# A change to a kernel

A Trainium2 kernel in Tile for eight cores. Each change is traced through the code before it is run; then its result is given, and at the end why.

## The inputs

From the reference program:

~~~python
kernel_name = 'mk_seq_postln_d1_jaxref_r8_c03fac'
~~~

The reference program's inputs, by name, type and shape, before any split over the cores:

~~~text
L0_attn_x: bfloat16 [1, 2048, 128]
L0_attn_Wq: bfloat16 [128, 128]
L0_attn_Wk: bfloat16 [128, 128]
L0_attn_Wv: bfloat16 [128, 256]
L0_attn_Wg: bfloat16 [128, 256]
L0_attn_Wgk1: bfloat16 [128, 16]
L0_attn_Wgk2: bfloat16 [16, 128]
L0_attn_bgk2: bfloat16 [128]
L0_attn_Wo: bfloat16 [256, 128]
L0_attn_g_norm_weight: bfloat16 [64]
L0_ffn_Wr: bfloat16 [128, 8]
L0_ffn_br: bfloat16 [8]
L0_ffn_W1: bfloat16 [8, 128, 512]
L0_ffn_b1: bfloat16 [8, 512]
L0_ffn_W2: bfloat16 [8, 512, 128]
L0_ffn_b2: bfloat16 [8, 128]
~~~

## The kernel

This version passes the check below.

~~~python
from contextlib import ExitStack
import concourse.bass as bass
from concourse import mybir
from concourse.masks import make_identity
ACT = mybir.ActivationFunctionType
OP = mybir.AluOpType
BF = mybir.dt.bfloat16
F32 = mybir.dt.float32
U16 = mybir.dt.uint16
ET = mybir.EngineType
def input_shard_spec():
    return {"L0_attn_x": (None, ("core_a", "core_b", "hbm"), None)}
def kernel(tc, ins, outs):
    nc = tc.nc
    PE, DV, SC, GP, SY = nc.tensor, nc.vector, nc.scalar, nc.gpsimd, nc.sync
    x, out = ins["L0_attn_x"], outs[0]
    def sync_dep(frm, to, why):
        tc.add_manual_dep(frm.ins, to.ins.name, mybir.DependencyInfo(mybir.DependencyClass.Sync, mybir.DependencyReason.DATA), reason=why)
    with tc.sbuf_pool(name="sb", bufs=1) as sb, tc.sbuf_pool(name="wk", bufs=4) as wk, tc.psum_pool(name="psd", bufs=1) as psd, tc.psum_pool(name="ps", bufs=7) as psp:
        def T(shape, dt, name):
            return sb.tile(shape, dt, name=name)
        def PS(shape, dt=F32, name="p"):
            return psp.tile(shape, dt, name=name, tag="ps")
        SC.preload_act_table_set("natural_log_exp_and_others")
        xn = T([128, 2, 128], BF, "xn")
        SY.dma_start(out=xn[:], in_=x[0].rearrange("(p t) d -> p t d", t=2))
        wg1 = T([128, 16], BF, "wg1")
        SC.dma_start(out=wg1[:], in_=ins["L0_attn_Wgk1"][:, :])
        wg2 = T([17, 128], BF, "wg2")
        SY.dma_start(out=wg2[0:16, :], in_=ins["L0_attn_Wgk2"][:, :])
        SC.dma_start(out=wg2[16:17, :], in_=ins["L0_attn_bgk2"][:].unsqueeze(0))
        wkv = T([128, 384], BF, "wkv")
        SY.dma_start(out=wkv[:, 0:128], in_=ins["L0_attn_Wk"][:, :])
        SY.dma_start(out=wkv[:, 128:384], in_=ins["L0_attn_Wv"][:, :])
        wq = T([128, 128], BF, "wq")
        SY.dma_start(out=wq[:], in_=ins["L0_attn_Wq"][:, :])
        wg = T([128, 256], BF, "wg")
        SY.dma_start(out=wg[:], in_=ins["L0_attn_Wg"][:, :])
        wo = T([128, 2, 128], BF, "wo")
        SY.dma_start(out=wo[:], in_=ins["L0_attn_Wo"].rearrange("(j p) d -> p j d", p=128))
        w1 = T([128, 8, 512], BF, "w1")
        w2 = T([128, 8, 4, 128], BF, "w2")
        w1d = ins["L0_ffn_W1"].rearrange("e d h -> d e h")
        w2d = ins["L0_ffn_W2"].rearrange("e (p c) d -> p e c d", c=4)
        SY.dma_start(out=w1[:, 0:4], in_=w1d[:, 0:4])
        gw = T([128, 1], BF, "gw")
        for j in range(2):
            SY.dma_start(out=gw[64 * j:64 * j + 64, :], in_=ins["L0_attn_g_norm_weight"][:].unsqueeze(1))
        wr = T([128, 8], BF, "wr")
        SY.dma_start(out=wr[:], in_=ins["L0_ffn_Wr"][:, :])
        br = T([128, 8], BF, "br")
        SY.dma_start(out=br[:], in_=ins["L0_ffn_br"][:].unsqueeze(0).broadcast_to([128, 8]))
        b1 = T([128, 8, 4], BF, "b1")
        SY.dma_start(out=b1[:], in_=ins["L0_ffn_b1"].rearrange("e (p c) -> p e c", c=4))
        b2 = T([8, 128], BF, "b2")
        SY.dma_start(out=b2[:], in_=ins["L0_ffn_b2"][:, :])
        late = [SY.dma_start(out=w2[:, 0:4], in_=w2d[:, 0:4]),
                SY.dma_start(out=w2[:, 4:8], in_=w2d[:, 4:8]),
                SY.dma_start(out=w1[:, 4:8], in_=w1d[:, 4:8])]
        idb = T([128, 128], BF, "idb")
        U = T([128, 128], BF, "U")
        Cx = T([128, 144], BF, "Cx")
        woT = T([128, 2, 128], BF, "woT")
        xtp = T([128, 2, 128], BF, "xtp")
        nlst, lst = T([128, 128], BF, "nlst"), T([128, 128], BF, "lst")
        nones, ones = T([128, 128], BF, "nones"), T([128, 128], BF, "ones")
        r1 = T([17, 256], BF, "r1")
        hm = T([128, 4, 64], BF, "hm")
        cm = T([128, 8, 4, 16], BF, "cm")
        at = [T([128, 8, 4, 16], BF, f"at{t}") for t in range(2)]
        one1 = T([1, 128], F32, "one1")
        big = T([1, 16], F32, "big")
        lt8, st8 = T([8, 8], F32, "lt8"), T([8, 8], F32, "st8")
        eps, f40 = T([128, 1], F32, "eps"), T([128, 1], F32, "f40")
        bo = T([128, 128], BF, "bo")
        io8 = T([128, 8], F32, "io8")
        wos = T([128, 2, 144], BF, "wos")
        MA = T([128, 512], BF, "MA")
        MB = T([128, 4, 128], BF, "MB")
        MAk = MA[:, 0:256].rearrange("p (i j) -> p i j", i=4)
        zd = T([128, 512], BF, "zd")
        pdum = psd.tile([128, 512], F32, name="pdum")
        msgt = T([1, 128], F32, "msgt")
        msg = T([128, 64], BF, "msg")
        evt = T([8, 128], F32, "evt")
        every = T([128, 8, 64], BF, "every")
        def tril(m, op, val, pat, base=0, mul=1):
            GP.memset(m[:], val)
            GP.affine_select(out=m[:], in_=m[:], pattern=pat, compare_op=op, fill=0.0, base=base, channel_multiplier=mul)
        def warm(*ns):
            for n in ns:
                PE.matmul(pdum[:, 0:n], lhsT=zd[:, 0:128], rhs=zd[:, 0:n], start=True, stop=True)
        def exp16(o, i):
            SC.activation(o, i, ACT.Exp, scale=-1.0 / 16)
        def mb_cols(i):
            n = 16 * (i + 5)
            DV.tensor_tensor(MB[:, i, 0:n], U[:, 16 * i + 71:16 * i + 72].broadcast_to([128, n]), U[:, 0:n], OP.subtract)
        with tc.manual_schedule(engines={ET.PE, ET.Activation, ET.DVE, ET.Pool}):
            make_identity(nc, idb[:])
            tril(U, OP.is_ge, 1.0, [[1, 128]], mul=-1)
            GP.memset(r1[:], 1.0)
            exchange = ExitStack()
            cc = exchange.enter_context(tc.collective(replica_groups=[list(range(8))], shared_outs=[evt[:], every[:]], sems=2))
            tril(nlst, OP.is_gt, -1.0, [[-1, 128]])
            GP.memset(nones[:], -1.0)
            GP.memset(big[:, 0:8], 0.0)
            GP.memset(big[:, 8:16], 1.0e6)
            tril(lt8, OP.is_gt, 1.0, [[-1, 8]])
            tril(st8, OP.is_gt, 1.0, [[1, 8]], mul=-1)
            tril(lst, OP.is_gt, 1.0, [[-1, 128]])
            GP.memset(ones[:], 1.0)
            GP.memset(one1[:], 1.0)
            GP.memset(hm[:], 0.0)
            for h in range(4):
                GP.memset(hm[32 * h:32 * h + 32, h, :], 1.0)
            tril(cm, OP.is_ge, 1.0, [[16, 8], [0, 4], [1, 16]], mul=-1)
            GP.memset(eps[:], 1e-5)
            GP.memset(f40[:], 40.0)
            GP.memset(bo[:], 0.0)
            GP.memset(bo[0:64, 0:64], 1.0 / 64)
            GP.memset(bo[64:128, 64:128], 1.0 / 64)
            GP.tensor_scalar(Cx[:, 0:128], idb[:], -1.0 / 128, None, OP.add)
            GP.iota(io8[:], pattern=[[1, 8]], base=0, channel_multiplier=0, allow_small_or_imprecise_dtypes=True)
            pid = SC.partition_id()
            tri = T([8, 8], F32, "tri")
            bigr = T([1, 8], F32, "bigr")
            DV.memset(zd[:], 0.0)
            DV.memset(MA[:, 0:256], 0.0)
            DV.memset(MB[:], 0.0)
            for t in range(2):
                DV.memset(at[t][:], 0.0)
            for i in range(3):
                mb_cols(i)
            warm(512, 512, 512, 256)
            px = [PS([128, 128], BF, name=f"px{t}") for t in range(2)]
            for t in range(2):
                PE.transpose(px[t][:], xn[:, t, :], idb[:])
            warm(128, 128, 128, 64)
            xt = T([128, 128, 2], BF, "xt")
            xtf = xt[:].rearrange("d p t -> d (p t)")
            DV.tensor_copy(xt[:, :, 0], px[0][:])
            SC.copy(xt[:, :, 1], px[1][:])
            pr = [PS([16, 128], name=f"pr{b}") for b in range(2)]
            for b in range(2):
                PE.matmul(pr[b][:], lhsT=wg1[:], rhs=xtf[:, 128 * b:128 * b + 128], start=True, stop=True)
            warm(128, 128, 128, 64)
            mb_cols(3)
            DV.tensor_copy(MA[:, 384:512], U[:])
            DV.tensor_copy(r1[0:16, 0:128], pr[0][:])
            SC.copy(r1[0:16, 128:256], pr[1][:])
            pz = PS([128, 2, 128], name="pz")
            for b in range(2):
                PE.matmul(pz[:, b, :], lhsT=r1[:, 128 * b:128 * b + 128], rhs=wg2[:], start=True, stop=True)
            for i in range(4):
                n = 16 * (i + 1)
                DV.tensor_tensor(MAk[:, i, 0:n], U[:, 16 * i + 7:16 * i + 8].broadcast_to([128, n]), U[:, 0:n], OP.subtract)
            DV.tensor_tensor(MA[:, 256:384].rearrange("p (i j) -> p i j", i=8), U[:].rearrange("p (i j) -> p i j", i=8),
                             U[:, 7::16].unsqueeze(2).broadcast_to([128, 8, 16]), OP.subtract)
            za = T([128, 2, 128], F32, "za")
            zab = T([128, 2, 128], BF, "zab")
            zm = T([128, 2, 128], BF, "zm")
            SC.activation(tri[:], lt8[:], ACT.Copy, scale=st8[:, bass.ds(pid, 1)])
            SC.copy(bigr[:], big[:, bass.ds(8 - pid, 8)])
            SC.activation(za[:], pz[:], ACT.Abs)
            SC.activation(za[:], za[:], ACT.Exp, scale=-1.0)
            SC.activation(zab[:], za[:], ACT.Ln, bias=1.0)
            DV.tensor_scalar(zm[:], pz[:], -160.0, 0.0, OP.max, OP.min)
            pkv = [PS([128, 384], name=f"pkv{b}") for b in range(2)]
            kv = T([128, 2, 384], BF, "kv")
            for b in range(2):
                PE.matmul(pkv[b][:], lhsT=xtf[:, 128 * b:128 * b + 128], rhs=wkv[:], start=True, stop=True)
            DV.tensor_copy(kv[:, 0, :], pkv[0][:])
            prv = PS([128, 2, 128], name="prv")
            prv2 = PS([128, 128], name="prv2")
            def sums(src, l, o, last):
                kw = dict(start=False, stop=last, skip_group_check=True)
                PE.matmul(prv[:, 0, :], lhsT=l[:], rhs=src[:, 0, :], **kw)
                PE.matmul(prv[:, 1, :], lhsT=l[:], rhs=src[:, 1, :], **kw)
                PE.matmul(prv[:, 0, :], lhsT=o[:], rhs=src[:, 1, :], **kw)
            PE.matmul(prv[:].rearrange("p a b -> p (a b)"), lhsT=zd[:, 0:128], rhs=zd[:, 0:256], start=True, stop=True)
            pk = PS([128, 256], name="pk")
            PE.matmul(pk[:], lhsT=wkv[:, 0:128], rhs=xtf, start=True, stop=True)
            sums(zm, nlst, nones, False)
            PE.matmul(prv2[:], lhsT=nlst[:], rhs=zm[:, 0, :], start=True, stop=False)
            pq = PS([128, 256], name="pq")
            PE.matmul(pq[:], lhsT=wq[:], rhs=xtf, start=True, stop=True)
            sums(zab, lst, ones, True)
            PE.matmul(prv2[:], lhsT=lst[:], rhs=zab[:, 0, :], start=False, stop=True)
            sp = T([128, 2, 128], BF, "sp")
            DV.tensor_tensor(sp[:], zab[:], zm[:], OP.subtract)
            SC.copy(kv[:, 1, :], pkv[1][:])
            erv = T([128, 3, 128], BF, "erv")
            exp16(erv[:, 0:2, :], prv[:])
            kr = T([128, 3, 128], BF, "kr")
            kt = T([128, 256], BF, "kt")
            qs = T([128, 256], BF, "qs")
            SCL = 32.0 ** -0.5
            DV.tensor_copy(kt[:, 0:128], pk[:, 0:128])
            DV.tensor_scalar(qs[:, 0:128], pq[:, 0:128], SCL, None, OP.mult)
            def mm_M(t, part):
                p = PS([128, 512], name=f"pM{t}{part}")
                PE.matmul(p[:], lhsT=sp[:, t, :], rhs=(MB[:].rearrange("p a b -> p (a b)") if part else MA[:]), start=True, stop=True)
                return p
            pM00 = mm_M(0, 0)
            ptot = PS([1, 128], name="ptot")
            for b in range(2):
                PE.matmul(ptot[:], lhsT=ones[:, 0:1], rhs=sp[:, b, :], start=(b == 0), stop=(b == 1))
            DV.tensor_tensor(kr[:, 0:2, :], erv[:, 0:2, :], kv[:, :, 0:128], OP.mult)
            DV.tensor_copy(msgt[:], ptot[:])
            DV.tensor_copy(kt[:, 128:256], pk[:, 128:256])
            pM01 = mm_M(0, 1)
            pS = PS([128, 64], name="pS")
            for b in range(2):
                for h in range(4):
                    PE.matmul(pS[32 * h:32 * h + 32, :], lhsT=kr[:, b, 32 * h:32 * h + 32], rhs=kv[:, b, 128 + 64 * h:192 + 64 * h],
                              start=(b == 0), stop=(b == 1), tile_position=(0, 32 * h))
            DV.tensor_copy(msg[:], pS[:])
            DV.tensor_scalar(qs[:, 128:256], pq[:, 128:256], SCL, None, OP.mult)
            s0, s1 = cc.sems
            inc0 = cc.remote_dma_broadcast_einops(evt[:], msgt[:], remote_sem=s0, repeat="R p f -> S (R p) f")
            inc1 = cc.remote_dma_broadcast_einops(every[:], msg[:], remote_sem=s1, repeat="R p f -> S p R f")
            cc.wait_inc(s0, inc0, acquire=[evt[:]])
            cc.wait_inc(s1, inc1, acquire=[every[:]])
            exchange.close()
            eA = [T([128, 512], BF, f"eA{t}") for t in range(2)]
            eB = [T([128, 4, 128], BF, f"eB{t}") for t in range(2)]
            qh = [T([128, 8, 16], BF, f"qh{t}") for t in range(2)]
            qbd = [T([128, 8, 4, 16], BF, f"qbd{t}") for t in range(2)]
            khe = [T([128, 4, 64], BF, f"khe{t}") for t in range(2)]
            kho = [T([128, 4, 128], BF, f"kho{t}") for t in range(2)]
            stb = T([128, 4, 64], BF, "stb")
            qi = T([128, 128], BF, "qi")
            qc = T([128, 256], BF, "qc")
            po = [PS([128, 2, 128], name=f"po{t}") for t in range(2)]
            def ex(t, p0, p1):
                exp16(eA[t][:], p0[:])
                exp16(eB[t][:].rearrange("p a b -> p (a b)"), p1[:])
            def q_hat(t):
                DV.tensor_tensor(qh[t][:].rearrange("p a b -> p (a b)"), qs[:, 128 * t:128 * t + 128], eA[t][:, 256:384], OP.mult)
            def q_bd(t, eng):
                eng.tensor_tensor(qbd[t][:], qh[t][:].unsqueeze(2).broadcast_to([128, 8, 4, 16]), hm[:, :, 0:16].unsqueeze(1).broadcast_to([128, 8, 4, 16]), OP.mult)
            def k_hat(t):
                DV.tensor_tensor(khe[t][:], eA[t][:, 0:256].rearrange("p (i j) -> p i j", i=4), kt[:, 128 * t:128 * t + 64].unsqueeze(1).broadcast_to([128, 4, 64]), OP.mult)
                DV.tensor_tensor(kho[t][:], eB[t][:], kt[:, 128 * t:128 * t + 128].unsqueeze(1).broadcast_to([128, 4, 128]), OP.mult)
            def scores(t):
                p = PS([128, 8, 4, 16], name=f"pat{t}")
                PE.matmul(p[64:128, 0:4].rearrange("p a b c -> p (a b c)"), lhsT=zd[:, 0:64], rhs=zd[:, 0:256], start=True, stop=True)
                for i in range(4):
                    PE.matmul(p[0:64, i], lhsT=khe[t][:, i, :], rhs=qbd[t][:, i], start=True, stop=True)
                for i in range(4):
                    PE.matmul(p[:, 4 + i], lhsT=kho[t][:, i, :], rhs=qbd[t][:, 4 + i], start=True, stop=True)
                return p
            def select(t, pat):
                DV.copy_predicated(at[t][:], cm[:].bitcast(U16), pat[:])
            def half(t, b):
                return po[t][:].rearrange("p j (i B I b) -> p j i B I b", i=4, B=2, b=2)[:, :, :, b]
            def perm(ap):
                return ap.rearrange("p (a i b t) -> p t i a b", i=4, b=2, t=2)
            def intra(b):
                for t in range(2):
                    for h in range(4):
                        h0 = 64 * (h % 2)
                        PE.matmul(half(t, b)[h0:h0 + 64, h // 2], lhsT=kv[:, b, 128 + 64 * h:192 + 64 * h],
                                  rhs=at[b][:, :, h, :].rearrange("p I (i b t) -> p t i I b", i=4, b=2)[:, t], start=False, stop=False, skip_group_check=True)
            ex(0, pM00, pM01)
            exp16(erv[:, 2, :], prv2[:])
            pM10 = mm_M(1, 0)
            pM11 = mm_M(1, 1)
            ex(1, pM10, pM11)
            pg = PS([128, 2, 2, 128], name="pg")
            for j in range(2):
                for t in range(2):
                    PE.matmul(pg[:, t, j, :], lhsT=wg[:, 128 * j:128 * j + 128], rhs=perm(xtf)[:, t], start=True, stop=True)
            pg = pg[:].rearrange("p t j n -> p t (j n)")
            for t in range(2):
                PE.matmul(po[t][:].rearrange("p a b -> p (a b)"), lhsT=zd[:, 0:128], rhs=zd[:, 0:256], start=True, stop=True)
            q_hat(0)
            k_hat(0)
            q_bd(0, DV)
            GP.tensor_tensor(kr[:, 2, :], erv[:, 2, :], kv[:, 0, 0:128], OP.mult)
            warm(256, 256)
            q_hat(1)
            q_bd(1, DV)
            k_hat(1)
            pw = PS([128, 8], name="pw")
            PE.matmul(pw[:], lhsT=one1[:], rhs=bigr[:], start=True, stop=False)
            PE.matmul(pw[:], lhsT=evt[:], rhs=tri[:], start=False, stop=True)
            GP.tensor_tensor(qi[:], qs[:, 128:256], eA[1][:, 384:512], OP.mult)
            GP.tensor_tensor(qc[:, 0:128], qs[:, 0:128], eA[0][:, 384:512], OP.mult)
            pats0 = scores(0)
            pwo = PS([128, 264], name="pwo")
            for j in range(2):
                PE.matmul(pwo[:, 128 * j:128 * j + 128], lhsT=wo[:, j, :], rhs=idb[:], start=True, stop=True)
            PE.matmul(pwo[:, 256:264], lhsT=Cx[:, 0:128], rhs=wr[:], start=True, stop=True)
            pP = PS([128, 64], name="pP")
            for h in range(4):
                PE.matmul(pP[32 * h:32 * h + 32, :], lhsT=kr[:, 2, 32 * h:32 * h + 32], rhs=kv[:, 0, 128 + 64 * h:192 + 64 * h],
                          start=True, stop=True, tile_position=(0, 32 * h))
            pats1 = scores(1)
            got = PE.matmul(pdum[0:64, 0:64], lhsT=every[:, 7, :], rhs=every[:, 0, :], start=True, stop=True)
            ws = T([128, 8], F32, "ws")
            NDG = 6
            dg = T([128, NDG, 128], BF, "dg")
            wev = T([128, 8 - NDG, 64], BF, "wev")
            sP = T([128, 64], BF, "sP")
            sg = T([128, 2, 256], F32, "sg")
            sgb = T([128, 2, 256], BF, "sgb")
            gt = T([128, 2, 256], BF, "gt")
            SC.activation(sg[:], pg, ACT.Relu, bias=f40[:])
            exp16(ws[:], pw[:])
            SC.activation(sg[:], sg[:], ACT.Exp, scale=-1.0, bias=f40[:])
            SC.copy(sP[:], pP[:])
            for s in range(NDG, 8):
                SC.activation(wev[:, s - NDG, :], every[:, s, :], ACT.Copy, scale=ws[:, s:s + 1])
            SC.activation(sg[:], sg[:], ACT.Ln, bias=1.0)
            SC.activation(sgb[:], sg[:], ACT.Exp, scale=-1.0)
            GP.affine_select(out=dg[:], in_=ws[:, 0:NDG].unsqueeze(2).broadcast_to([128, NDG, 128]), pattern=[[0, NDG], [-1, 128]], compare_op=OP.is_equal, fill=0.0, base=0, channel_multiplier=1)
            GP.tensor_tensor(stb[:], sP[:].unsqueeze(1).broadcast_to([128, 4, 64]), hm[:], OP.mult)
            GP.tensor_tensor(qc[:, 128:256], qi[:], eA[0][:, 511:512].broadcast_to([128, 128]), OP.mult)
            select(0, pats0)
            warm(256)
            psi = PS([128, 64], name="psi")
            for s in range(8):
                if s < NDG:
                    PE.matmul(psi[:], lhsT=dg[:, s, :], rhs=every[:, s, :], start=(s == 0), stop=False)
                else:
                    PE.matmul(psi[:], lhsT=idb[:], rhs=wev[:, s - NDG, :], start=False, stop=(s == 7))
            intra(0)
            sin = T([128, 4, 64], BF, "sin")
            select(1, pats1)
            DV.tensor_tensor(sin[:], psi[:].unsqueeze(1).broadcast_to([128, 4, 64]), hm[:], OP.mult)
            for t in range(2):
                for j in range(2):
                    PE.matmul(half(t, 1)[:, j], lhsT=stb[:, 2 * j:2 * j + 2, :].rearrange("p a b -> p (a b)"), rhs=perm(qi[:])[:, t], start=False, stop=False, skip_group_check=True)
            intra(1)
            DV.tensor_copy(woT[:].rearrange("p j k -> p (j k)"), pwo[:, 0:256])
            DV.tensor_copy(Cx[:, 128:136], pwo[:, 256:264])
            DV.tensor_tensor(Cx[:, 136:144], pwo[:, 256:264], Cx[:, 128:136], OP.subtract)
            for t in range(2):
                for j in range(2):
                    PE.matmul(po[t][:, j, :], lhsT=sin[:, 2 * j:2 * j + 2, :].rearrange("p a b -> p (a b)"), rhs=perm(qc[:])[:, t], start=False, stop=True, skip_group_check=True)
            pwc = PS([128, 2, 136], name="pwc")
            for j in range(2):
                PE.matmul(pwc[:, j, :], lhsT=woT[:, j, :], rhs=Cx[:, 0:136], start=True, stop=True)
                PE.matmul(pwc[:, j, 128:136], lhsT=woT[:, j, :], rhs=Cx[:, 136:144], start=False, stop=True, skip_group_check=True)
            DV.tensor_tensor(gt[:], sgb[:], pg, OP.mult)
            DV.tensor_scalar(wos[:, :, 0:136], pwc[:], gw[:], None, OP.mult)
            GP.tensor_copy(xtp[:].rearrange("d t (i a b) -> d t i a b", i=4, b=2), xt[:].rearrange("d (a i b) t -> d t i a b", i=4, b=2))
            for d in late:
                sync_dep(d, got, "weights behind the state exchange")
            WIDE = ((0, 1), (1, 1), (3, 1), (4, 1), (5, 1), (7, 1))
            nb1 = T([128, 8, 4], F32, "nb1")
            b1z = T([128, 2 * len(WIDE), 8], BF, "b1z")
            GP.tensor_scalar(nb1[:], b1[:], -1.0, None, OP.mult)
            GP.memset(b1z[:], 0.0)
            for k, (e, c2) in enumerate(WIDE):
                GP.tensor_copy(b1z[:, 2 * k:2 * k + 2, e], b1[:, e, 2 * c2:2 * c2 + 2])
            gtt = gt[:].rearrange("p t (j n) -> p t j n", j=2)
            sq = [T([128, 2, 128], BF, f"sq{t}") for t in range(2)]
            og = [T([128, 2, 128], BF, f"og{t}") for t in range(2)]
            of = [T([128, 2, 128], BF, f"of{t}") for t in range(2)]
            rl = [T([128, 256], F32, f"rl{t}") for t in range(2)]
            rs = [T([128, 2, 128], BF, f"rs{t}") for t in range(2)]
            pms = [PS([128, 256], name=f"pms{t}") for t in range(2)]
            pa = [PS([128, 144], name=f"pa{t}") for t in range(2)]
            px1 = [PS([128, 128], BF, name=f"px1{t}") for t in range(2)]
            x1 = T([128, 2, 128], F32, "x1")
            x1n = T([128, 2, 128], BF, "x1n")
            x1b = T([128, 2, 128], BF, "x1b")
            sqj = T([128, 2, 128], BF, "sqj")
            ss = T([128, 2], F32, "ss")
            rr = T([128, 2], F32, "rr")
            scr = T([128, 2, 8], F32, "scr")
            mx = T([128, 2, 8], F32, "mx")
            ix = T([128, 2, 8], mybir.dt.uint32, "ix")
            ww = T([128, 2], F32, "ww")
            ed = T([128, 2], F32, "ed")
            we = T([128, 2, 8], F32, "we")
            wt2 = T([128, 2, 8], F32, "wt2")
            web = T([128, 2, 8], BF, "web")
            wtb = T([8, 2, 128], BF, "wtb")
            acc = T([128, 2, 128], F32, "acc")
            bb = T([128, 2, 128], F32, "bb")
            cen = T([128, 2, 128], F32, "cen")
            b2c = T([8, 128], BF, "b2c")
            fin = T([128, 256], BF, "fin")
            st62 = T([128, 2, 6], F32, "st62")
            mv2 = T([128, 2, 2], F32, "mv2")
            rr2 = T([128, 2], F32, "rr2")
            hb, py, ph, ty = [None] * 8, [None] * 8, {}, {}
            psc = pdum[:, 0:16].rearrange("p (t e) -> p t e", t=2)
            pwt = pdum[0:8, 0:256].rearrange("p (t n) -> p t n", t=2)
            pbc = pdum[0:8, 256:384]
            pbb = pdum[:, 256:512].rearrange("p (t d) -> p t d", t=2)
            def w1p(e, c2):
                if hb[e] is None:
                    hb[e] = wk.tile([128, 4, 256], BF, name="hb")
                p = ph[e, c2] = PS([128, 2, 256], name="ph")
                for k2 in range(2):
                    PE.matmul(p[:, k2, :], lhsT=w1[:, e, 2 * c2 + k2::4], rhs=x1bf, start=True, stop=True)
            def ev_act(e, c2, ks=(0, 1)):
                for k2 in ks:
                    c = 2 * c2 + k2
                    SC.activation(hb[e][:, c, :], ph[e, c2][:, k2, :], ACT.Relu, bias=b1[:, e, c:c + 1])
            def ev_dve(e, c2):
                assert (e, c2) in WIDE
                c = slice(2 * c2, 2 * c2 + 2)
                DV.tensor_tensor(hb[e][:, c, :], ph[e, c2][:], nb1[:, e, c].unsqueeze(2).broadcast_to([128, 2, 256]), OP.max)
            def ffn2(e):
                if e < 4:
                    if e % 2 == 0:
                        py[e] = PS([128, 2, 2, 128], name="py")
                        py[e], py[e + 1] = py[e][:, 0], py[e][:, 1]
                else:
                    py[e] = PS([128, 2, 128], name="py")[:]
                for t in range(2):
                    for c in range(4):
                        PE.matmul(py[e][:, t, :], lhsT=hb[e][:, c, 128 * t:128 * t + 128], rhs=w2[:, e, c, :], start=(c == 0), stop=(c == 3))
            def scale(e):
                y = ty[e] = wk.tile([128, 2, 128], F32, name="ty")
                DV.tensor_tensor(y[:], py[e], we[:, :, e:e + 1].broadcast_to([128, 2, 128]), OP.mult)
            def comb(e, first=None):
                if e not in ty:
                    scale(e)
                GP.tensor_tensor(acc[:], (first if first is not None else acc)[:], ty[e][:], OP.add)
            def comb_dve(e):
                for t in range(2):
                    DV.scalar_tensor_tensor(acc2[:, t, :], py[e][:, t, :], we[:, t, e:e + 1], acc2[:, t, :], OP.mult, OP.add)
            def score(t, part):
                c = 128 + 8 * part
                DV.scalar_tensor_tensor(scr[:, t, :], pa[t][:, c:c + 8], rr[:, t:t + 1], scr[:, t, :] if part else br[:], OP.mult, OP.add)
            def top2():
                for t in range(2):
                    DV.max(mx[:, t, :], scr[:, t, :])
                DV.tensor_tensor(ed[:], mx[:, :, 1], mx[:, :, 0], OP.subtract)
            def top2_index():
                for t in range(2):
                    DV.max_index(ix[:, t, :], mx[:, t, :], scr[:, t, :])
                for k, w_ in ((0, we), (1, wt2)):
                    DV.tensor_tensor(w_[:], io8[:].unsqueeze(1).broadcast_to([128, 2, 8]), ix[:, :, k:k + 1].broadcast_to([128, 2, 8]), OP.is_equal)
            def weights():
                DV.tensor_scalar(ww[:], ed[:], 1.0, None, OP.add)
                DV.tensor_tensor(wt2[:], wt2[:], ed[:].unsqueeze(2).broadcast_to([128, 2, 8]), OP.mult)
                DV.reciprocal(ww[:], ww[:])
                DV.tensor_tensor(we[:], we[:], wt2[:], OP.add)
                DV.tensor_tensor(we[:], we[:], ww[:].unsqueeze(2).broadcast_to([128, 2, 8]), OP.mult)
                GP.tensor_copy(web[:], we[:])
            def bias_const():
                PE.matmul(pbc, lhsT=idb[0:8, 0:8], rhs=b2[:], start=True, stop=False)
                for k in range(len(WIDE)):
                    e, c2 = WIDE[k]
                    for k2 in range(2):
                        PE.matmul(pbc, lhsT=b1z[:, 2 * k + k2, :], rhs=w2[:, e, 2 * c2 + k2, :], start=False, stop=(k == len(WIDE) - 1 and k2 == 1))
            def bias2():
                for t in range(2):
                    PE.matmul(pwt[:, t, :], lhsT=web[:, t, :], rhs=idb[:], start=True, stop=True)
                SC.copy(wtb[:], pwt)
            def bias2_mm():
                for t in range(2):
                    PE.matmul(pbb[:, t, :], lhsT=wtb[:, t, :], rhs=b2c[:], start=True, stop=True)
            def bias2_add():
                DV.tensor_tensor(bb[:], x1[:], pbb, OP.add)
            SC.activation(sq[0][:], po[0][:], ACT.Square)
            SC.activation(sq[1][:], po[1][:], ACT.Square)
            DV.tensor_tensor(og[0][:], gtt[:, 0], po[0][:], OP.mult)
            DV.tensor_tensor(og[1][:], gtt[:, 1], po[1][:], OP.mult)
            for t in range(2):
                PE.matmul(pms[t][:], lhsT=bo[:], rhs=sq[t][:].rearrange("p a b -> p (a b)"), start=True, stop=True)
            for t in range(2):
                PE.matmul(pa[t][:], lhsT=xtp[:, t, :], rhs=Cx[:], start=True, stop=False)
            warm(512, 512)
            DV.scalar_tensor_tensor(wos[:, :, 136:144], pwc[:, :, 128:136], gw[:], wos[:, :, 128:136], OP.mult, OP.subtract)
            for t in range(2):
                SC.activation(rl[t][:], pms[t][:], ACT.Ln, bias=eps[:])
            for t in range(2):
                SC.activation(rs[t][:].rearrange("p a b -> p (a b)"), rl[t][:], ACT.Exp, scale=-0.5)
                DV.tensor_tensor(of[t][:], og[t][:], rs[t][:], OP.mult)
                for j in range(2):
                    PE.matmul(pa[t][:], lhsT=of[t][:, j, :], rhs=wos[:, j, :], start=False, stop=(j == 1))
                if t == 0:
                    warm(256)
            warm(512)
            bias_const()
            for t in range(2):
                SC.activation(sqj[:, t, :], pa[t][:, 0:128], ACT.Square, accum_out=ss[:, t:t + 1])
            SC.activation(rr[:], ss[:], ACT.Ln, scale=1.0 / 128, bias=eps[:])
            SC.activation(rr[:], rr[:], ACT.Exp, scale=-0.5)
            DV.tensor_scalar(x1n[:, 0, :], pa[0][:, 0:128], rr[:, 0:1], None, OP.mult)
            SC.activation(x1n[:, 1, :], pa[1][:, 0:128], ACT.Copy, scale=rr[:, 1:2])
            for t in range(2):
                PE.transpose(px1[t][:], x1n[:, t, :], idb[:])
            score(0, 0)
            score(1, 0)
            score(0, 1)
            DV.tensor_copy(x1b[:, 0, :], px1[0][:])
            SC.copy(b2c[:], pbc)
            SC.copy(x1b[:, 1, :], px1[1][:])
            x1bf = x1b[:].rearrange("p a b -> p (a b)")
            score(1, 1)
            top2()
            for t in range(2):
                SC.activation(x1[:, t, :], pa[t][:, 0:128], ACT.Copy, scale=rr[:, t:t + 1])
            w1p(0, 0)
            ev_act(0, 0)
            w1p(0, 1)
            ev_dve(0, 1)
            SC.activation(ed[:], ed[:], ACT.Exp)
            w1p(1, 0)
            ev_act(1, 0)
            w1p(1, 1)
            top2_index()
            ev_dve(1, 1)
            w1p(2, 0)
            ev_act(2, 0)
            weights()
            w1p(2, 1)
            ev_act(2, 1)
            ffn2(0)
            w1p(3, 1)
            ev_dve(3, 1)
            w1p(3, 0)
            ev_act(3, 0)
            ffn2(1)
            w1p(4, 1)
            ev_dve(4, 1)
            bias2()
            w1p(4, 0)
            ev_act(4, 0)
            scale(0)
            scale(1)
            GP.tensor_tensor(acc[:], ty[0][:], ty[1][:], OP.add)
            ffn2(2)
            w1p(5, 0)
            ev_act(5, 0)
            bias2_mm()
            bias2_add()
            GP.tensor_tensor(acc[:], acc[:], bb[:], OP.add)
            ffn2(3)
            comb(2)
            comb(3)
            w1p(5, 1)
            ev_dve(5, 1)
            w1p(6, 0)
            ev_act(6, 0)
            ffn2(4)
            scale(4)
            acc2 = ty[4]
            w1p(7, 1)
            ev_dve(7, 1)
            w1p(6, 1)
            ev_act(6, 1)
            ffn2(5)
            w1p(7, 0)
            ev_act(7, 0)
            comb_dve(5)
            for t in range(2):
                DV.tensor_tensor(acc[:, t, :], acc2[:, t, :], acc[:, t, :], OP.add)
            acc2 = acc
            ffn2(6)
            comb_dve(6)
            py7 = [PS([128, 128], name=f"py7{t}") for t in range(2)]
            for t in range(2):
                for c in (2, 3, 0, 1):
                    PE.matmul(py7[t][:], lhsT=hb[7][:, c, 128 * t:128 * t + 128], rhs=w2[:, 7, c, :], start=(c == 2), stop=(c == 1))
                DV.scalar_tensor_tensor(acc[:, t, :], py7[t][:], we[:, t, 7:8], acc[:, t, :], OP.mult, OP.add)
            for t in range(2):
                DV.bn_stats(st62[:, t, :], acc[:, t, :])
            for t in range(2):
                DV.bn_aggr(mv2[:, t, :], st62[:, t, :])
            SC.activation(rr2[:], mv2[:, :, 1], ACT.Ln, bias=eps[:])
            SC.activation(rr2[:], rr2[:], ACT.Exp, scale=-0.5)
            for t in range(2):
                DV.tensor_scalar(cen[:, t, :], acc[:, t, :], mv2[:, t, 0:1], None, OP.subtract)
            DV.tensor_scalar(fin[:, 0:128], cen[:, 0, :], rr2[:, 0:1], None, OP.mult)
            SC.activation(fin[:, 128:256], cen[:, 1, :], ACT.Copy, scale=rr2[:, 1:2])
        ev = [T([128, 512], BF, f"ev{i}") for i in range(4)]
        od = out[0].rearrange("(q i b) d -> i q (b d)", i=4, b=4)
        with tc.collective(replica_groups=[list(range(8))], shared_outs=[e[:] for e in ev], sems=4) as cc:
            for i in range(4):
                inc = cc.remote_dma_broadcast_einops(ev[i][:], fin[32 * i:32 * i + 32, :], remote_sem=cc.sems[i], repeat="R (a b) f -> S (R a) (b f)", sizes={"b": 2})
                cc.wait_inc(cc.sems[i], inc, acquire=[ev[i][:]])
        for i in range(4):
            SY.dma_start(out=od[i], in_=ev[i][:])
~~~

## The check

Each version is built for the chip and then run in the instruction-level simulator with its race detector on. The run must end, and the outputs must be finite and agree with the reference within bounds. A version can fail by a data race, a semaphore race, a deadlock, NaN or inf, wrong values, a read of memory that it has not written, or a refusal by the build. The simulator fills memory that was never written with NaN and refuses most reads of bytes that still belong to an earlier tile. Tile gives a tile its slot at its first write; tiles of one tag take their slots in the order in which the code first writes them, while other ready work may be reordered; a deadlock over slots is found when the kernel is built.

## Change 1, to the kernel above

~~~diff
--- before.py
+++ after.py
@@ -23,7 +23,7 @@
             return psp.tile(shape, dt, name=name, tag="ps")
         SC.preload_act_table_set("natural_log_exp_and_others")
         xn = T([128, 2, 128], BF, "xn")
-        SY.dma_start(out=xn[:], in_=x[0].rearrange("(p t) d -> p t d", t=2))
+        GP.dma_start(out=xn[:], in_=x[0].rearrange("(p t) d -> p t d", t=2))
         wg1 = T([128, 16], BF, "wg1")
         SC.dma_start(out=wg1[:], in_=ins["L0_attn_Wgk1"][:, :])
         wg2 = T([17, 128], BF, "wg2")
@@ -110,16 +110,9 @@
             tril(lst, OP.is_gt, 1.0, [[-1, 128]])
             GP.memset(ones[:], 1.0)
             GP.memset(one1[:], 1.0)
-            GP.memset(hm[:], 0.0)
-            for h in range(4):
-                GP.memset(hm[32 * h:32 * h + 32, h, :], 1.0)
-            tril(cm, OP.is_ge, 1.0, [[16, 8], [0, 4], [1, 16]], mul=-1)
+            GP.affine_select(out=cm[:], in_=cm[:], pattern=[[16, 8], [0, 4], [1, 16]], compare_op=OP.is_ge, fill=0.0, base=0, channel_multiplier=-1)
             GP.memset(eps[:], 1e-5)
             GP.memset(f40[:], 40.0)
-            GP.memset(bo[:], 0.0)
-            GP.memset(bo[0:64, 0:64], 1.0 / 64)
-            GP.memset(bo[64:128, 64:128], 1.0 / 64)
-            GP.tensor_scalar(Cx[:, 0:128], idb[:], -1.0 / 128, None, OP.add)
             GP.iota(io8[:], pattern=[[1, 8]], base=0, channel_multiplier=0, allow_small_or_imprecise_dtypes=True)
             pid = SC.partition_id()
             tri = T([8, 8], F32, "tri")
@@ -127,10 +120,15 @@
             DV.memset(zd[:], 0.0)
             DV.memset(MA[:, 0:256], 0.0)
             DV.memset(MB[:], 0.0)
-            for t in range(2):
-                DV.memset(at[t][:], 0.0)
+            DV.memset(cm[:], 1.0)
+            DV.memset(hm[:], 0.0)
+            for h in range(4):
+                DV.memset(hm[32 * h:32 * h + 32, h, :], 1.0)
+            DV.tensor_scalar(Cx[:, 0:128], idb[:], -1.0 / 128, None, OP.add)
             for i in range(3):
                 mb_cols(i)
+            for t in range(2):
+                SC.copy(at[t][:].rearrange("p a b c -> p (a b c)"), zd[:])
             warm(512, 512, 512, 256)
             px = [PS([128, 128], BF, name=f"px{t}") for t in range(2)]
             for t in range(2):
@@ -146,6 +144,9 @@
             warm(128, 128, 128, 64)
             mb_cols(3)
             DV.tensor_copy(MA[:, 384:512], U[:])
+            DV.memset(bo[:], 0.0)
+            DV.memset(bo[0:64, 0:64], 1.0 / 64)
+            DV.memset(bo[64:128, 64:128], 1.0 / 64)
             DV.tensor_copy(r1[0:16, 0:128], pr[0][:])
             SC.copy(r1[0:16, 128:256], pr[1][:])
             pz = PS([128, 2, 128], name="pz")
~~~

### Trace

1. Hunks in order.
 - Hunk 1: the load of `xn` moves from `SY.dma_start` to `GP.dma_start`; same tile, same access pattern.
 - Hunk 2: on Pool, the memsets of `hm` and `bo`, the `tensor_scalar` into `Cx[:, 0:128]` and the `tril(cm, ...)` call are removed; one `GP.affine_select(out=cm[:], in_=cm[:], ...)` stands in place of the `tril`.
 - Hunk 3: on DVE, `DV.memset(cm[:], 1.0)`, the `hm` memsets and the `Cx` write are added; the two zero memsets of `at` become `SC.copy` from `zd`.
 - Hunk 4: three DVE memsets of `bo` are added after `DV.tensor_copy(MA[:, 384:512], U[:])`.
 No PSUM tile, tag or explicit semaphore changes.

2. Hunk 1: does Pool issue bring a cast or a changed layout? `xn` is bf16, and the old load on SY had the same source and destination. The Trainium skill's DMA page says a cast needs the gpsimd path, so a load that SY could carry has no cast, and a plain copy is also allowed from Pool. The first readers are `PE.transpose(px[t][:], xn[:, t, :], idb[:])`, later in the code, and the tracked write-to-read dependency on `xn` gives them a wait on the full DMA. The load stands before the `make_identity` work on Pool and waits on nothing in it. This closes.

3. Hunk 2, `cm`. Before, `tril(cm, OP.is_ge, 1.0, ...)` expanded to two Pool instructions: `GP.memset(m[:], val)` with val 1.0, then `GP.affine_select(out=m[:], in_=m[:], ...)`. The memset gave the bytes that the select reads. Now only the select remains there. Its input is all of `cm`, shape [128, 8, 4, 16], which is 512 bf16 elements or 1024 bytes per partition.

4. Who writes `cm` before that read? The lines naming `cm` in code order are: `cm = T([128, 8, 4, 16], BF, "cm")`, a declaration without a write; the `GP.affine_select`; `DV.memset(cm[:], 1.0)`, further down after `DV.memset(MB[:], 0.0)`; and `DV.copy_predicated(at[t][:], cm[:].bitcast(U16), pat[:])` in `select`. The memset comes after the select in the code.

5. Could the DVE memset still run first, since DVE is another engine and is free early? Dependencies are drawn from access history in the order in which the instructions are traced. When the select is traced, `cm` has no writer, so the select gets no wait for data. When the memset is traced, `cm` has an earlier reader and writer, the select, so the memset must wait for it (write after read, write after write). The tracked order is select, then memset, with DVE held until Pool finishes. No schedule reverses this, and the two accesses are ordered, so it is not a race.

6. The values, by hand. The predicate for partition p, i, h, c is 16·i + c − p >= 0. At p = 0 every element is kept, so all 512 are taken from the unwritten input. At p = 64, the elements with i >= 4 are kept and i < 4 become 0.0. At p = 127 only i = 7, c = 15 is kept, in each of 4 heads. On every partition some kept element comes from memory that holds only the simulator's NaN fill. `cm` is in pool `sb` with bufs=1 under its own name, so there is no earlier tile of that name whose data could stand in.

7. What would follow if the read were let through? The memset then sets all 512 elements to 1.0, so `select` would copy every score, including those with token p later than 16·i + c. For t = 0, column 0 would take keys p = 1 to 63 as well as 0. The causal mask is lost and `intra` adds future tokens: finite but wrong values. The NaN in `cm` itself would be overwritten before `copy_predicated`. This is a second, later consequence of the same reversal.

8. `hm`: `DV.memset(hm[:], 0.0)` and four partition slices starting at 0, 32, 64, 96 now run on DVE in the right order, zero first. The first reader is `q_bd(0, DV)`, later on the same engine, with `GP.tensor_tensor(stb...)` later still. Tracked dependencies cover both. Closed.

9. `Cx[:, 0:128]`: DVE reads `idb`, written on Pool by `make_identity` earlier in the code, and writes 127/128 on the diagonal and −1/128 elsewhere, both exact in bf16. The first reader, the `pwo[:, 256:264]` matmul, is later. Closed.

10. `at`: `SC.copy(at[t][:].rearrange(...), zd[:])` has 8·4·16 = 512 output elements against 512 in `zd`, both bf16 in SBUF. `DV.memset(zd[:], 0.0)` is above it in the code, so the copy has a writer. `select` overwrites under the mask afterwards. Closed.

11. `bo`: zero memset, then the two 64 by 64 blocks at partitions 0 and 64, all on DVE. The reader is the `pms` matmul, far below. 1/64 is exact in bf16. Closed.

12. Does the new wait of DVE on Pool make a cycle? The select needs nothing from DVE, and the Pool instructions in front of it are memsets and selects on Pool-owned tiles plus the opening of the exchange, which stood there already. The DVE stream resumes when the select ends. No cycle is seen.

13. Weighing: the certain fault is the Pool select reading `cm` before any instruction has written it, on every schedule, early in the kernel. The lost causal mask would come only after that. The forecast is a stop on a read of never-written memory, with wrong values as the fallback if that read were tolerated.

Verdict before the run: it reads memory that it has not written, or goes out of bounds (chance of passing: 3 in 100).

### Result

The version read memory that it had not written, or went out of bounds.

~~~text
concourse.bass_interp.WorkerFailure: Worker process crashed during simulation: 1 (exit code 1), 2 (exit code 1), 3 (exit code 1), 4 (exit code 1), 5 (exit code 1), 6 (exit code 1), 7 (exit code 1), 8 (exit code 1)
Worker 1 raised RuntimeError: Attempt to read data for sbuf tensor cm_151 (id: 31) accessed memory that's uninitialized
(The other workers' errors are in this exception's `raised`, and on stderr.)
~~~

## Trying a fix

Steps 3 to 5 found this fault: the message's `cm_151` is the tile `cm`, read uninitialized by the Pool `affine_select` traced before `DV.memset(cm[:], 1.0)`; all 8 workers fail alike. The repair must put the DVE memset before the select.

~~~diff
--- before.py
+++ after.py
@@ -111,4 +111,5 @@
             GP.memset(ones[:], 1.0)
             GP.memset(one1[:], 1.0)
+            DV.memset(cm[:], 1.0)
             GP.affine_select(out=cm[:], in_=cm[:], pattern=[[16, 8], [0, 4], [1, 16]], compare_op=OP.is_ge, fill=0.0, base=0, channel_multiplier=-1)
             GP.memset(eps[:], 1e-5)
@@ -121,5 +122,4 @@
             DV.memset(MA[:, 0:256], 0.0)
             DV.memset(MB[:], 0.0)
-            DV.memset(cm[:], 1.0)
             DV.memset(hm[:], 0.0)
             for h in range(4):
~~~

With the memset traced first, the select waits for DVE and reads 512 written ones per partition, so `cm` is again the causal mask when `copy_predicated` reads it. The memset waits on nothing, so Pool and DVE form no cycle. No tile or byte is added. What remains is a second fault hidden behind the first, but the moves of `xn`, `hm`, `Cx`, `at` and `bo` each keep their writes before their reads. Chance of passing: 94 in 100.

The patched version passed the check.

The patch cures the fault: the select now waits for a DVE fill, and no memset of `cm` follows it. In the simulator, the pass also bears out the other moves; the patched version was not run on a chip. No part of the change is given up. "all 8 workers fail alike" goes too far: all exited with code 1, but only worker 1's error is printed. The code shows no second place to mend.

## Why change 1 failed

The deciding rule comes from the language's dependency tracking: where two engines touch the same bytes of a tile and at least one of them writes, the order follows the code's order of accesses. In the starting kernel `tril` protected these lines, since `GP.memset(m[:], val)` stood directly before the select on the same tile.

A chip would be harmed by the failing version too, on the code's evidence (not run): whatever the select read, the later memset leaves `cm` at 1.0 everywhere, and `select` then copies non-causal scores.

The trace in hindsight. The forecast before the run of change 1 was right. Steps 4 and 5 decided it, and they hold.

Step 12 is false in its list: "the Pool instructions in front of it are memsets and selects on Pool-owned tiles plus the opening of the exchange". The load `GP.dma_start(out=xn[:], ...)`, moved there by this change, also stands in front; it waits on nothing in DVE, so the absence of a cycle stands.

The counts in steps 3 and 6 hold: 8·4·16 = 512 elements, 1024 bytes; at p = 127 one column in each of 4 heads is kept.

Step 7's second fault, the lost mask, was not run on its own; the patched version lacks it, since its only memset of `cm` comes before the select. The passing run keeps the moves of `xn`, `hm`, `Cx`, `at` and `bo`, which settles those doubts for the simulator.

To carry over. When a helper that fills a tile and then masks it in place is split into separate lines, as here over two engines, check that the fill still stands before the mask in the code: the tracking keeps that order, so a late fill leaves the mask reading unwritten bytes and then erases its result.
